# A change to a kernel

A Trainium2 kernel in raw Bass. Each change is traced through the code before it is run; then its result is given, and at the end why.

## The inputs

From the reference program:

~~~python
kernel_name = 'mk_seq_preln_d1_jaxref_r8_246a9d'
~~~

The reference program's inputs, by name, type and shape:

~~~text
L0_attn_x: float32 [4, 256, 256]
L0_attn_w_attn: float32 [256, 768]
L0_attn_b_attn: float32 [768]
L0_attn_w_proj: float32 [256, 256]
L0_attn_b_proj: float32 [256]
L0_ffn_router_w: float32 [64, 256]
L0_ffn_w1: float32 [64, 96, 256]
L0_ffn_v1: float32 [64, 96, 256]
L0_ffn_w2: float32 [64, 96, 256]
~~~

## The kernel

This version passes the check below. Parts that the changes do not touch are left out, as marked.

~~~python
from contextlib import ExitStack
import concourse.bass as bass
from concourse import mybir
F32 = mybir.dt.float32
BF16 = mybir.dt.bfloat16
F16 = mybir.dt.float16
U32 = mybir.dt.uint32
ALU = mybir.AluOpType
ACT = mybir.ActivationFunctionType
AX = mybir.AxisListType
P = 128
B, T, C = 4, 256, 256
H, D = 16, 16
E, TOPK, F, CAP = 64, 8, 96, 32
KC = C // P
HT = T // P
NT = B * HT
HG = 8
NU = B * H // HG
PARTS = [(0, 0), (0, 1), (1, 0), (1, 1), (0, 2), (2, 0)]
KP = D * len(PARTS)
EPS = 1e-5
SCALE = D ** -0.5
MASKED = -1e30
EG = P // CAP
NG = E // EG
ROW = C + E
NTOK = B * T
TS = P // B
FINISH = [2, 3, 0, 1]
W2S = 9
PIECES = 6
STP = 3
WARM_UP = 11
BATCH = {"project": lambda s: (s - 4) // 2 if s % 2 == 0 and s >= 4 else None,
         "router": lambda s: (s - 5) // 2 if s % 2 and s >= 5 else None,
         "weights": lambda s: (s - 6) // 2 if s % 2 == 0 and s >= 6 else None}
N_PACK = 1 + len(PARTS) + sum(pq > pk for pq, pk in PARTS)
ATTN_CONSTS = 2
MOE_CONSTS = 5 + NG // 2
ALWAYS = 3
MORE = 4
AHEAD = 4
def misc_schedule():
    order = []
    for s in range(NU):
        if s:
            order.append(("negmax", s - 1))
        if BATCH["router"](s) is not None:
            order += [("xt", BATCH["router"](s)), ("logits", BATCH["router"](s))]
        if BATCH["project"](s) is not None:
            order.append(("proj", BATCH["project"](s)))
    order += [("negmax", NU - 1), ("proj", B - 2), ("xt", B - 2), ("logits", B - 2), ("proj", B - 1), ("xt", B - 1),
              ("logits", B - 1)]
    return {use: n for n, use in enumerate(order)}
def build(nc, x, wqk, bqk, wv, bv, wproj, bproj, rwt, w13, w2, out):
    with ExitStack() as ctx:
        ent = ctx.enter_context
        def sb(name, shape, dt):
            return ent(nc.sbuf_tensor(name, shape, dt))
        def sem(name):
            return ent(nc.semaphore(name))
        x_sb = sb("x_sb", [P, NT, C], F32)
        id32 = sb("id32", [P, P], F32)
        id16 = sb("id16", [P, P], BF16)
        causal = sb("causal", [P, P], BF16)
        before = sb("before", [P, 7, P], BF16)
        ones = sb("ones", [P, 4 * P], BF16)
        zero16 = sb("zero16", [P, P], BF16)
        need = sb("need", [E, 1], F32)
        need_at = sb("need_at", [E, HT * B], F32)
        digit = sb("digit", [1, 2, NG // 2], F32)
        past = sb("past", [1, 2, 2, NG // 2], F32)
        reach_f = sb("reach_f", [1, 2], F32)
        reach_i = sb("reach_i", [1, 2], U32)
        spread = sb("spread", [E, NG, P], BF16)
        tokid = sb("tokid", [P, NTOK], F16)
        w_proj = sb("w_proj", [P, KC, C], F32)
        w_rt = sb("w_rt", [P, KC, E], F32)
        b_v = sb("b_v", [P, C], F32)
        b_proj = sb("b_proj", [P, C], F32)
        b_qk = sb("b_qk", [P, 4], F32)
        stats = sb("stats", [P, B, HT, 6], F32)
        mv = sb("mv", [P, B, HT, 2], F32)
        ve = sb("ve", [P, B, HT], F32)
        rstd = sb("rstd", [P, B, HT], F32)
        mhalf = sb("mhalf", [P, HT], F32)
        sel = sb("sel", [P, NT, E], BF16)
        slot_c = sb("slot_c", [P, 2], F32)
        pc = sb("pc", [P, EG], F32)
        eq4 = sb("eq4", [P, EG], F32)
        cnt = sb("cnt", [P, HT, NG], F32)
        tok_n = sb("tok_n", [P, NG], F32)
# ... lines 94 to 115 left out
        def place(name, shape, dt, offset=None):
            n = size[dt]
            for d in shape[1:]:
                n *= d
            n = (n + 31) // 32 * 32
            if offset is None:
                offset = at[0]
                at[0] += n
                assert at[0] <= top, (name, at[0], top)
            return nc.alloc_sbuf_tensor_at(name, shape, dt, offset=offset)
        rows_at = at[0]
        rows = place("rows", [P, NT, ROW], F32)
        x_tok = nc.alloc_sbuf_tensor_at("x_tok", [P, NT, C], F32, offset=rows_at)
        W13B, W2B = EG * KC * 2 * F * 4, EG * C * 4
        w13_at, w2_at = {}, {}
# ... lines 131 to 137 left out
        vz_at = at[0]
        vz = place("vz", [P, NT, H, 32], F32)
        for n in range(4):
            w2_at[5 + n] = vz_at + n * W2B
# ... lines 142 to 149 left out
        res = place("res", [P, 2, 4, T], F32)
        a_end = at[0] = max(at[0], a_at + 5 * W13B + W2B)
        free_chunks = min(3, (top - a_end) // W13B)
        for n in range(5):
# ... lines 154 to 176 left out
        xrow = nc.dram_tensor("xrow", [NTOK, ROW], F32, kind="Internal").ap()
        ps = [ent(nc.psum_tensor(f"pair{n}", [P, 1024], F32)) for n in range(4)]
        def bank(n):
            return ps[n // 2][:, (n % 2) * 512:(n % 2) * 512 + 512]
# ... lines 181 to 183 left out
        ones_ready, slotc_ready = sem("ones_ready"), sem("slotc_ready")
        v_ones, id_ready, attn_const, moe_const = sem("v_ones"), sem("id_ready"), sem("attn_const"), sem("moe_const")
        var_ready, rstd_ready, xn_ready = sem("var_ready"), sem("rstd_ready"), sem("xn_ready")
        xt_ps, xt_ready = sem("xt_ps"), sem("xt_ready")
# ... lines 188 to 202 left out
        rows_out = [sem(f"rows_out{b}") for b in range(B)]
        need_ready, need_ps, need_in, x_tok_in, zero_ready = (sem("need_ready"), sem("need_ps"), sem("need_in"),
                                                              sem("x_tok_in"), sem("zero_ready"))
        cum_ps, cumc_dve, cumc_act = sem("cum_ps"), sem("cumc_dve"), sem("cumc_act")
        spread_ps, count_dve, count_act, tok_ready = (sem("spread_ps"), sem("count_dve"), sem("count_act"),
# ... lines 208 to 215 left out
        tokn_ready = sem("tokn_ready")
        hot_ready, comb_ps, fin_ready, out_done = sem("hot_ready"), sem("comb_ps"), sem("fin_ready"), sem("out_done")
        dve_step = sem("dve_step")
        pool_step = sem("pool_step")
        MISC = misc_schedule()
        misc = bank(7)
        up_bank, down_bank = bank(4), bank(5)
        def pv_bank(u):
            return bank(6 if u < NU - 1 else 0)
        def rank_bank(g, half):
            return bank((2 if g < AHEAD and g % 2 else 6) + half)
        N_SMALL = 4 * 16
        q_of = lambda b, g, h, lo, hi, k: pack[b][0:k, h, 0, g, lo:hi]
# ... lines 229 to 231 left out
        def _(sp):
            def load_w13(g):
                sp.dma_start(w13_sb[g][:, :, :, :], w13[g]).then_inc(w13_in[g], 16)
            def load_w2(g):
                sp.dma_start(w2_sb[g % W2S][:, :, :], w2[g]).then_inc(w2_in[g], 16)
            def load_x(b):
                sp.dma_start(x_sb[:, b::B, :], x[b].rearrange("(h p) c -> p h c", p=P)).then_inc(x_in[b], 16)
            load_x(0)
            sp.dma_start(w_qk[:, :, :], wqk.rearrange("(k p) n -> p k n", p=P)).then_inc(wqk_in, 16)
# ... lines 241 to 253 left out
            for b in range(B):
                pair = spl[:, b % 2, :, :]
                for n, (pq, pk) in enumerate(PARTS):
                    if n == 0:
                        sp.wait_ge(h_ready, 4 * (b + 1))
                    if n == 1:
                        sp.wait_ge(m_ready, b + 1)
                    if n == 4:
                        sp.wait_ge(l_ready, b + 1)
                    dst = pack[b][n * D:(n + 1) * D, :, :, :, :]
                    iq, ik = 2 * pq, 2 * pk + 1
                    if ik > iq:
                        sp.dma_start(dst.rearrange("d h a g t -> d h (a g t)"),
                                     pair[:, iq:ik + 1:ik - iq, :]).then_inc(packed[b], 16)
                    else:
                        sp.dma_start(dst[:, :, 0, :, :].rearrange("d h g t -> d h (g t)"),
                                     pair[:, iq, :]).then_inc(packed[b], 16)
                        sp.dma_start(dst[:, :, 1, :, :].rearrange("d h g t -> d h (g t)"),
                                     pair[:, ik, :]).then_inc(packed[b], 16)
                if b < 3:
                    load_w13(b)
            late = list(range(3, 8))
            for s in range(1, 2 * B + 6):
                if s <= NU:
                    u = s - 1
                    sp.wait_ge(misc_free, MISC["negmax", u] + 1)
                    sp.dma_start(pack[u // 2][KP:KP + 2, :, 0, u % 2, :], nmt[:, u % 2, :])\
                      .then_inc(negrow_in[u % 2], 16)
                if s == 1:
                    for b in range(B):
                        sp.wait_ge(packed[b], 16 * N_PACK)
                    sp.wait_ge(l_ready, B)
                    sp.wait_ge(v_ready, HT * B)
                if late:
                    load_w13(late.pop(0))
                    if not late:
                        load_w2(0)
                for b in range(B):
                    if s == 2 * b + 4:
                        sp.wait_ge(st_ps, STP * (2 * b + 2))
                        load_w13(8 + 2 * b)
                        load_w13(9 + 2 * b)
                        load_w2(1 + b)
                    if s == 2 * b + 7:
                        sp.wait_ge(rows_ready, HT * (b + 1))
                        sp.dma_start(xrow.rearrange("(h s b) c -> b s h c", b=B, h=HT)[b],
                                     rows[:, b::B, :]).then_inc(rows_out[b], 16)
                if s == 2 * B + 4:
                    sp.wait_ge(pv_ps, NU)
                    for n in range(5, W2S):
                        load_w2(n)
            for b in range(B):
                sp.wait_ge(rows_out[b], 16)
            for b in range(B):
                for j in range(NT // HT):
                    sp.dma_start(x_tok[TS * b:TS * (b + 1), j::NT // HT, :],
                                 x_sb[TS * j:TS * (j + 1), b::B, :]).then_inc(x_tok_in, 16)
            for g in range(W2S, NG):
                sp.wait_ge(down_ps, g - W2S + 1)
                load_w2(g)
            for n, pair in enumerate(FINISH):
                sp.wait_ge(fin_ready, n + 1)
                for k in (2 * pair, 2 * pair + 1):
                    sp.dma_start(out[:, k * TS:(k + 1) * TS, :], x_tok[:, k, :]).then_inc(out_done, 16)
            sp.wait_ge(out_done, 16 * NT)
        @block.gpsimd
        def _(pool):
            steps = [0]
            def link(ins):
                steps[0] += 1
                ins.then_inc(pool_step, 1)
                pool.wait_ge(pool_step, steps[0])
            link(pool.memset(id32[:, :], 0.0))
            pool.affine_select(out=id32[:, :], in_=id32[:, :], compare_op=ALU.not_equal, fill=1.0, base=0,
                               pattern=[[-1, P]], channel_multiplier=1).then_inc(id_ready, 1)
            link(pool.memset(mhalf[:, :], -0.5))
            def pow_rstd(b, ready, done):
                pool.wait_ge(ready, b + 1)
                pool.tensor_tensor(out=rstd[:, b, :], in0=ve[:, b, :], in1=mhalf[:, :],
                                   op=ALU.pow).then_inc(done, 1)
            for b in range(B - 1):
                pow_rstd(b, var_ready, rstd_ready)
                if b == 0:
                    pool.memset(vz[:, 0::B, :, D:], 1.0).then_inc(v_ones, 1)
            for b in range(B):
                pool.wait_ge(m_ready, b + 1)
                if b >= 2:
                    pool.wait_ge(packed[b - 2], 16 * N_PACK)
                pool.tensor_tensor(out=spl[:, b % 2, 4:6, :].rearrange("p a n -> p (a n)"),
                                   in0=res[:, b % 2, :, :].rearrange("p m t -> p (m t)"),
                                   in1=spl[:, b % 2, 2:4, :].rearrange("p a n -> p (a n)"),
                                   op=ALU.subtract).then_inc(l_ready, 1)
                if b == 0:
                    pow_rstd(B - 1, var_ready, rstd_ready)
                    for n in range(1, B):
                        pool.memset(vz[:, n::B, :, D:], 1.0).then_inc(v_ones, 1)
                pool.wait_ge(xn_ready, HT * (b + 1))
                if b == 0:
                    pool.wait_ge(small_in, N_SMALL)
                for t in range(HT):
                    pool.tensor_tensor(out=x_sb[:, t * B + b, :], in0=x_sb[:, t * B + b, :], in1=b_proj[:, :],
                                       op=ALU.add).then_inc(xb_ready, 1)
                if b == 1:
                    link(pool.memset(id16[:, :], 0.0))
                    pool.affine_select(out=id16[:, :], in_=id16[:, :], compare_op=ALU.not_equal, fill=1.0, base=0,
                                       pattern=[[-1, P]], channel_multiplier=1).then_inc(attn_const, 1)
                    link(pool.memset(causal[:, :], 0.0))
                    pool.affine_select(out=causal[:, :], in_=causal[:, :], compare_op=ALU.is_ge, fill=MASKED, base=0,
                                       pattern=[[-1, P]], channel_multiplier=1).then_inc(attn_const, 1)
            def causal_zero(n):
                pool.wait_ge(exp_done, n + 1)
                buf, j = n % (2 * STP), n % STP
                v = pt[:, buf, :].rearrange("p (h t) -> p h t", t=T if j < 2 else P)[:, :, 0:P]
                pool.affine_select(out=v, in_=v, compare_op=ALU.is_ge, fill=0.0, base=0,
                                   pattern=[[0, 4 if j < 2 else 8], [1, P]], channel_multiplier=-1)\
                    .then_inc(causal_done, 1)
            def moe_consts(part):
                if part == 0:
                    link(pool.memset(before[:, :, :], 1.0))
                    pool.affine_select(out=before[:, 0:3, :], in_=before[:, 0:3, :], compare_op=ALU.is_gt, fill=0.0,
                                       base=0, pattern=[[0, 3], [1, P]], channel_multiplier=-1).then_inc(moe_const, 1)
                    pool.affine_select(out=before[:, 3:7, :], in_=before[:, 3:7, :], compare_op=ALU.is_ge, fill=0.0,
                                       base=0, pattern=[[0, 4], [1, P]], channel_multiplier=-1).then_inc(moe_const, 1)
                elif part == 1:
                    link(pool.memset(spread[:, :, :], 0.0))
                elif part == 2:
                    pool.affine_select(out=spread[:, :, :].rearrange("e g (q c) -> e g q c", q=EG),
                                       in_=spread[:, :, :].rearrange("e g (q c) -> e g q c", q=EG),
                                       compare_op=ALU.not_equal, fill=1.0, base=0,
                                       pattern=[[-EG, NG], [-1, EG], [0, CAP]], channel_multiplier=1)\
                        .then_inc(moe_const, 1)
                elif part == 3:
                    pool.iota(tokid[:, :].rearrange("p (k b s) -> p k b s", k=NT, b=B),
                              pattern=[[P, NT], [1, B], [B, TS]], base=0, channel_multiplier=0,
                              allow_small_or_imprecise_dtypes=True).then_inc(moe_const, 1)
                elif part == 4:
                    pool.memset(zero16[:, :], 0.0).then_inc(zero_ready, 1)
                    for n in range(NG // 2):
                        pool.memset(digit[:, :, n], 4.0 ** n).then_inc(moe_const, 1)
                    link(pool.memset(eq4[:, :], 1.0))
                    link(pool.affine_select(out=eq4[:, :], in_=eq4[:, :], compare_op=ALU.is_ge, fill=0.0, base=0,
                                            pattern=[[-CAP, EG]], channel_multiplier=1))
                    link(pool.affine_select(out=eq4[:, :], in_=eq4[:, :], compare_op=ALU.is_ge, fill=0.0,
                                            base=CAP - 1, pattern=[[CAP, EG]], channel_multiplier=-1))
                    link(pool.iota(pc[:, :], pattern=[[-CAP, EG]], base=0, channel_multiplier=1,
                                   allow_small_or_imprecise_dtypes=True))
                    pool.tensor_tensor(out=pc[:, :], in0=pc[:, :], in1=eq4[:, :], op=ALU.mult)\
                        .then_inc(moe_const, 1)
            for s in range(1, NU):
                if s == 2:
                    causal_zero(0)
                if s >= 2:
                    causal_zero(STP * (s - 2) + 1)
                    causal_zero(STP * (s - 2) + 2)
                if s > 1:
                    causal_zero(STP * (s - 1))
                if BATCH["project"](s) is not None:
                    pow_rstd(BATCH["project"](s), var2_ready, rstd2_ready)
                if s >= 3:
                    moe_consts(s - 3)
            for n in range(STP * (NU - 2) + 1, STP * NU - 1):
                causal_zero(n)
            pow_rstd(B - 2, var2_ready, rstd2_ready)
            causal_zero(STP * NU - 1)
            pow_rstd(B - 1, var2_ready, rstd2_ready)
            def gather(g):
                if g % 2 == 0:
                    pool.wait_ge(tok_ready, g // 2 + 1)
                if g == 0:
                    for b in range(B):
                        pool.wait_ge(rows_out[b], 16)
                if g >= 4:
                    pool.wait_ge(xg_ps, g - 3)
                    pool.wait_ge(gate_ready, g - 3)
                pool.indirect_dma_start(out=grow[:, g % 4, :], out_offset=None, in_=xrow,
                                        in_offset=bass.IndirectOffsetOnAxis(ap=tok_i[:, g:g + 1], axis=0))\
                    .then_inc(row_in[g % 4], 16)
            for g in range(NG):
                gather(g)
        @block.scalar
        def _(act):
            def copy_xt(b):
                act.wait_ge(xt_ps, b + 1)
                if b >= 2:
                    act.wait_ge(v_ps, b - 1)
                act.activation(xnt[:, b % 2, :, :].rearrange("p k t -> p (k t)"), bank(b % 2),
                               ACT.Copy).then_inc(xt_ready, 1)
            copy_xt(0)
# ... lines 442 to 455 left out
            def exp_piece(n):
                act.wait_ge(st_ps, n + 1)
                if n >= 2 * STP:
                    act.wait_ge(pv_ps, n // STP - 1)
                act.activation(pt[:, n % (2 * STP), :], ps[1 + n % 2][:, :], ACT.Exp).then_inc(exp_done, 1)
            def copy_negmax(u):
                act.wait_ge(misc_ps, MISC["negmax", u] + 1)
                if u >= 2:
                    act.wait_ge(negrow_in[u % 2], 16 * (u // 2))
                act.activation(nmt[:, u % 2, :], misc[0:2 * HG, 0:P].bitcast(BF16), ACT.Copy).then_inc(misc_free, 1)
            def copy_yv(u):
                act.wait_ge(pv_ps, u + 1)
                if u:
                    act.wait_ge(yv_ps, u)
                act.activation(yv[:, :, :].rearrange("p a t -> p (a t)"), pv_bank(u), ACT.Copy).then_inc(yv_ready, 1)
            def copy_yt(u):
                act.wait_ge(yt_ps, u + 1)
                if u >= 4:
                    act.wait_ge(misc_ps, MISC["proj", u // 2 - 2] + 1)
                act.activation(y_t[:, u // 2 % 2, u % 2, :], pv_bank(u)[:, 0:T], ACT.Copy).then_inc(yt_ready, 1)
            def copy_xn2(b):
                act.wait_ge(misc_ps, MISC["xt", b] + 1)
                act.activation(xt2[:, :, :].rearrange("p k t -> p (k t)"), misc[:, :], ACT.Copy).then_inc(misc_free, 1)
            def copy_logits(b):
                act.wait_ge(misc_ps, MISC["logits", b] + 1)
                if b:
                    act.wait_ge(sel_ready, b)
                    act.wait_ge(e_ready, 2 * HT * b)
                act.activation(lg[:, :, :].rearrange("p t e -> p (t e)"), misc[:, 0:HT * E],
                               ACT.Copy).then_inc(misc_free, 1)
            def router_exps(b):
                act.wait_ge(negm_ready, b + 1)
                if b:
                    act.wait_ge(rows_ready, HT * b)
                for t in range(HT):
                    act.activation(e8[:, t, :], m8[:, t, :], ACT.Exp, bias=negm[:, t:t + 1],
                                   accum_out=wsum[:, t:t + 1]).then_inc(e_ready, 1)
                    act.activation(ee[:, t, :], lg[:, t, :], ACT.Exp, bias=negm[:, t:t + 1]).then_inc(e_ready, 1)
            for s in range(1, NU):
# ... lines 495 to 512 left out
                if s >= 2:
                    copy_yv(s - 2)
                if router is not None and s < NU - 1:
                    router_exps(router)
            exp_piece(STP * (NU - 2) + 1)
# ... lines 518 to 533 left out
            def count(g):
                act.wait_ge(spread_ps, HT * (g + 1))
                if g:
                    act.wait_ge(count_act, g)
                act.activation(junk[:, 1, :], rank_bank(g, 1), ACT.Sign, bias=slot_c[:, 1:2], scale=-1.0,
                               accum_out=cnt[:, 1, g:g + 1]).then_inc(count_act, 1)
# ... lines 540 to 544 left out
            for g in range(NG):
# ... lines 546 to 561 left out
                if g >= 2:
                    act.wait_ge(comb_ps, g - 1)
                act.activation(y3[:, g % 2, 0, :], down_bank[:, 0:C], ACT.Copy,
                               scale=gate[:, g:g + 1]).then_inc(yh_ready, 1)
        @block.tensor
        def _(pe):
            def transpose_x(b):
                pe.wait_ge(xn_ready, HT * (b + 1))
                if b == 0:
                    pe.wait_ge(id_ready, 1)
                if b >= 2:
                    pe.wait_ge(xt_ready, b - 1)
                for t in range(HT):
                    for k in range(KC):
                        mm = pe.transpose(bank(b % 2)[:, k * T + t * P:k * T + (t + 1) * P],
                                          xn[:, b, t, k * P:(k + 1) * P], id32[:, :])
                mm.then_inc(xt_ps, 1)
            def qk(b):
                pe.wait_ge(xt_ready, b + 1)
                if b == 0:
                    pe.wait_ge(scaled, 2)
                if b >= 2:
                    pe.wait_ge(r_ready, 4 * (b - 1))
                for m in range(4):
                    for k in range(KC):
                        mm = pe.matmul(ps[1 + b % 2][:, m * T:(m + 1) * T], w_qk[:, k, m * P:(m + 1) * P],
                                       xnt[:, b % 2, k, :], start=(k == 0), stop=(k == KC - 1))
                mm.then_inc(qk_ps, 1)
            def v(b):
                if b == 0:
                    pe.wait_ge(wv_in, 16)
                if b >= 2:
                    pe.wait_ge(v_ready, HT * (b - 1))
                for t in range(HT):
                    for k in range(KC):
                        mm = pe.matmul(bank(6 + b % 2)[:, t * C:(t + 1) * C], xnt[:, b % 2, k, t * P:(t + 1) * P],
                                       w_v[:, k, :], start=(k == 0), stop=(k == KC - 1))
                mm.then_inc(v_ps, 1)
            def keep_clock(n, unused):
                for _ in range(n):
                    pe.matmul(bank(unused), ones[:, 0:P], ones[:, :], start=True, stop=True)
            pe.wait_ge(ones_ready, 1)
            keep_clock(WARM_UP, 7)
# ... lines 605 to 610 left out
            def scores(u, p):
                b, g, n = u // 2, u % 2, PIECES * u + p
                if n == 0:
                    pe.wait_ge(attn_const, ATTN_CONSTS)
                    pe.wait_ge(xt_ready, B)
                if p == 0 and g == 0:
                    pe.wait_ge(packed[b], 16 * N_PACK)
                if n >= 2:
                    pe.wait_ge(max_done, n - 1)
                nh, w, qt = (4, P, 0) if p < 2 else (2, T, 1)
                h0 = 4 * p if p < 2 else 2 * (p - 2)
                o = bank(p % 2).rearrange("q (h k) -> q h k", k=w)
                pe.matmul(o[:, :, w - P:w], id16[:, :], causal[:, :].unsqueeze(1).to_broadcast([P, nh, P]),
                          start=True, stop=False, skip_group_check=True)
                for h in range(nh):
                    mm = pe.matmul(o[:, h, :], q_of(b, g, h0 + h, qt * P, (qt + 1) * P, KP),
                                   k_of(b, g, h0 + h, 0, w, KP), start=False, stop=(h == nh - 1),
                                   skip_group_check=True)
                mm.then_inc(s_ps, 1)
            def negmax(u):
                pe.wait_ge(nmp_ready, u + 1)
                misc_wait("negmax", u)
                o = misc[0:2 * HG, 0:P].bitcast(BF16)
                for t in range(HT):
                    mm = pe.transpose(o[:, t * P:(t + 1) * P],
                                      nmp[:, u % 2, t, :, :].rearrange("p a h -> p (a h)"), id16[:, :])
                mm.then_inc(misc_ps, 1)
            def misc_wait(kind, n):
                if MISC[kind, n]:
                    pe.wait_ge(misc_free, MISC[kind, n])
                else:
                    pe.wait_ge(v_ready, HT * B)
            def scores_t(u, j):
# ... lines 644 to 652 left out
                if j < 2:
                    for h in range(4):
                        mm = pe.matmul(o[:, h * T:(h + 1) * T], k_of(b, g, 4 * j + h, 0, P, KP + 2),
                                       q_of(b, g, 4 * j + h, 0, T, KP + 2), start=True, stop=True)
                else:
                    for h in range(HG):
                        mm = pe.matmul(o[:, h * P:(h + 1) * P], k_of(b, g, h, P, T, KP + 2),
                                       q_of(b, g, h, P, T, KP + 2), start=True, stop=True)
                mm.then_inc(st_ps, 1)
            def pv(u):
# ... lines 663 to 667 left out
                elif u == NU - 1:
                    pe.wait_ge(max_done, PIECES * NU)
                else:
                    pe.wait_ge(yt_ready, u)
                for half in range(2):
                    for kt in range(HT):
                        for q in range(4):
                            h = 4 * half + q
                            buf = STP * u + (half if kt == 0 else 2)
                            n = T if kt == 0 else P
                            c0 = (q if kt == 0 else h) * n
                            mm = pe.matmul(pv_bank(u)[32 * q:32 * q + 32, half * T + kt * P:(half + 1) * T],
                                           vz[:, kt * B + b, HG * g + h, :], pt[:, buf % (2 * STP), c0:c0 + n],
                                           start=(half == 0 and kt == 0), stop=(half == 1 and kt == 1),
                                           skip_group_check=True)
                mm.then_inc(pv_ps, 1)
            def queries_on_partitions(u):
                pe.wait_ge(yv_ready, u + 1)
                for t in range(HT):
                    for half in range(2):
                        mm = pe.transpose(pv_bank(u)[:, t * T + half * P:t * T + (half + 1) * P],
                                          yv[:, half, t * P:(t + 1) * P], id32[:, :])
                mm.then_inc(yv_ps, 1)
            def dims_on_partitions(u):
                pe.wait_ge(yn_ready, u + 1)
                for t in range(HT):
                    mm = pe.transpose(pv_bank(u)[:, t * P:(t + 1) * P],
                                      yn[:, t * HG:(t + 1) * HG, :].rearrange("p h d -> p (h d)"), id32[:, :])
                mm.then_inc(yt_ps, 1)
            def project(b, t):
                if t == 0:
                    pe.wait_ge(yt_ready, 2 * b + 2)
                    misc_wait("proj", b)
                for k in range(KC):
                    mm = pe.matmul(misc[:, t * C:(t + 1) * C], y_t[:, b % 2, k, t * P:(t + 1) * P],
                                   w_proj[:, k, :], start=(k == 0), stop=(k == KC - 1))
                if t == HT - 1:
                    mm.then_inc(misc_ps, 1)
            def transpose_xn2(b):
                pe.wait_ge(xn2_ready, HT * (b + 1))
                misc_wait("xt", b)
                for t in range(HT):
                    for k in range(KC):
                        mm = pe.transpose(misc[:, k * T + t * P:k * T + (t + 1) * P],
                                          rows[:, t * B + b, k * P:(k + 1) * P], id32[:, :])
                mm.then_inc(misc_ps, 1)
            def logits(b):
                misc_wait("logits", b)
                for t in range(HT):
                    for k in range(KC):
                        mm = pe.matmul(misc[:, t * E:(t + 1) * E], xt2[:, k, t * P:(t + 1) * P], w_rt[:, k, :],
                                       start=(k == 0), stop=(k == KC - 1))
                mm.then_inc(misc_ps, 1)
            def ranks(b):
                pe.wait_ge(sel_ready, b + 1)
                if b == 0:
                    pe.wait_ge(moe_const, MOE_CONSTS)
                    pe.wait_ge(max_done, PIECES * NU)
                    pe.wait_ge(yt_ready, NU)
                in_order = before[:, 3 - b:7 - b, :].rearrange("p a t -> p (a t)")
                for half, tile, r in [(0, b, in_order), (1, b, ones[:, :]), (1, B + b, in_order)]:
                    mm = pe.matmul(bank(half)[0:E, :], sel[:, tile, :], r, start=(b == 0 and tile == b),
                                   stop=(b == B - 1 and r is in_order))
                    if b == B - 1 and r is in_order:
                        mm.then_inc(cum_ps, 1)
            for s in range(NU):
# ... lines 734 to 771 left out
            project(B - 2, 0)
            project(B - 2, 1)
            scores_t(NU - 1, 1)
            scores_t(NU - 1, 2)
            pv(NU - 2)
            pe.wait_ge(max_done, PIECES * NU)
            keep_clock(3, 1)
            queries_on_partitions(NU - 2)
            keep_clock(2, 1)
            pv(NU - 1)
            dims_on_partitions(NU - 2)
            transpose_xn2(B - 2)
            queries_on_partitions(NU - 1)
            logits(B - 2)
            dims_on_partitions(NU - 1)
            project(B - 1, 0)
            project(B - 1, 1)
            for b in range(B - 1):
                ranks(b)
            pe.wait_ge(exp_done, STP * NU)
            keep_clock(6, 4)
            transpose_xn2(B - 1)
            keep_clock(4, 4)
            logits(B - 1)
            keep_clock(7, 4)
            ranks(B - 1)
            keep_clock(4, 4)
            def spread_ranks(g):
                if AHEAD > g >= 2:
                    pe.wait_ge(count_dve, g - 1)
                    pe.wait_ge(count_act, g - 1)
                elif g >= AHEAD:
                    pe.wait_ge(count_act, g)
                for half in range(HT):
                    pe.matmul(rank_bank(g, half), spread[:, g, :], cumc[:, half * 512:(half + 1) * 512],
                              start=True, stop=True).then_inc(spread_ps, 1)
            pe.wait_ge(cumc_dve, 1)
            pe.wait_ge(cumc_act, 1)
            pe.wait_ge(misc_free, len(MISC))
            for g in range(AHEAD):
                spread_ranks(g)
            def transpose_rows(g):
                pe.wait_ge(row_in[g % 4], 16 * (g // 4 + 1))
                if g:
                    pe.wait_ge(hh_ready, g)
                for k in range(KC):
                    mm = pe.transpose(up_bank[:, k * P:(k + 1) * P], grow[:, g % 4, k * P:(k + 1) * P], id32[:, :])
                mm.then_inc(xg_ps, 1)
            def part(g, n, tiles):
                for t in tiles:
                    mm = pe.matmul(bank(t // 2)[:, (t % 2) * C:(t % 2 + 1) * C], onehot[:, g % 2, t * P:(t + 1) * P],
                                   y3[:, g % 2, n, :], start=False, stop=(g == NG - 1 and n == 2),
                                   skip_group_check=True)
                    if n == 2 and t < ALWAYS and (t == ALWAYS - 1 or g == NG - 1):
                        mm.then_inc(comb_ps, 1)
            def combine(g, n):
                if n == 0:
                    pe.wait_ge(hot_ready, g + 1)
                    pe.wait_ge(yh_ready, g + 1)
                elif n == 1:
                    pe.wait_ge(ym_ready, g + 1)
                else:
                    pe.wait_ge(yl_ready, g + 1)
                    word, place = reach[g // (NG // 2)], 4 ** (g % (NG // 2))
                    with pe.If((word & 3 * place) > 0):
                        for m in range(3):
                            part(g, m, range(ALWAYS, MORE))
                        with pe.If((word & 2 * place) > 0):
                            for m in range(3):
                                part(g, m, range(MORE, NT))
                part(g, n, range(ALWAYS))
            pe.wait_ge(need_ready, 1)
            pe.transpose(bank(0)[0:1, 0:E], need[:, :], id32[0:E, 0:E]).then_inc(need_ps, 1)
            pe.wait_ge(count_dve, AHEAD)
            pe.wait_ge(count_act, AHEAD)
            pe.wait_ge(zero_ready, 1)
            for n in (2, 3, 1):
                pe.matmul(bank(n), zero16[:, :], ones[:, :], start=True, stop=False, skip_group_check=True)
            keep_clock(6, 4)
            transpose_rows(0)
            for g in range(NG + 1):
                if g < NG:
                    pe.wait_ge(xg_ready, g + 1)
                    pe.wait_ge(w13_in[g], 16)
                    for k in range(KC):
                        for q in range(EG):
                            mm = pe.matmul(up_bank[q * CAP:(q + 1) * CAP, 0:2 * F],
                                           xgt[:, g % 2, k, q * CAP:(q + 1) * CAP], w13_sb[g][:, q, k, :],
                                           start=(k == 0), stop=(k == KC - 1))
                    mm.then_inc(up_ps, 1)
                    if g + AHEAD < NG:
                        spread_ranks(g + AHEAD)
                if g:
                    combine(g - 1, 0)
                if g < NG:
                    pe.wait_ge(hh_ready, g + 1)
                    if g:
                        pe.wait_ge(yr_ready, g)
                    pe.transpose(down_bank[0:F, 0:P], hh[:, :], id32[:, :]).then_inc(ht_ps, 1)
                if g:
                    combine(g - 1, 1)
                if g + 1 < NG:
                    transpose_rows(g + 1)
                if g < NG:
                    pe.wait_ge(ht_ready, g + 1)
                    pe.wait_ge(w2_in[g], 16)
                    for q in range(EG):
                        mm = pe.matmul(down_bank[q * CAP:(q + 1) * CAP, 0:C], ht[:, g % 2, q * CAP:(q + 1) * CAP],
                                       w2_sb[g % W2S][:, q, :], start=True, stop=True)
                    mm.then_inc(down_ps, 1)
                if g == 0:
                    pe.wait_ge(need_in, 1)
                    pe.matmul(bank(0), zero16[:, :], ones[:, :], start=True, stop=False, skip_group_check=True)
                    reach = [pe.value_load(reach_i[0:1, w:w + 1]) for w in range(2)]
                if g:
                    combine(g - 1, 2)
        @block.vector
        def _(dve):
            steps = [0]
            def link(ins):
                steps[0] += 1
                ins.then_inc(dve_step, 1)
                dve.wait_ge(dve_step, steps[0])
            def moments(b):
                for t in range(HT):
                    ins = dve.bn_stats(stats[:, b, t, :], x_sb[:, t * B + b, :])
                    if t == HT - 1:
                        link(ins)
                for t in range(HT):
                    ins = dve.bn_aggr(mv[:, b, t, :], stats[:, b, t, :])
                    if t == HT - 1:
                        link(ins)
                return dve.tensor_scalar(ve[:, b, :], mv[:, b, :, 1], EPS, None, ALU.add)
            def moments1(b):
                dve.wait_ge(x_in[b], 16)
                moments(b).then_inc(var_ready, 1)
            def norm1(b):
                dve.wait_ge(rstd_ready, b + 1)
                for t in range(HT):
                    dve.tensor_scalar(xn[:, b, t, :], x_sb[:, t * B + b, :], mv[:, b, t, 0:1],
                                      rstd[:, b, t:t + 1], ALU.subtract, ALU.mult).then_inc(xn_ready, 1)
            dve.memset(ones[:, :], 1.0).then_inc(ones_ready, 1)
# ... lines 914 to 942 left out
            def row_max(u, p):
                n = PIECES * u + p
                dve.wait_ge(s_ps, n + 1)
                w, qt = (P, 0) if p < 2 else (T, 1)
                h0, nh = (4 * p, 4) if p < 2 else (2 * (p - 2), 2)
                dve.tensor_reduce(nm[:, u % 2, qt, h0:h0 + nh], bank(p % 2).rearrange("q (h k) -> q h k", k=w),
                                  AX.X, ALU.max, negate=True).then_inc(max_done, 1)
            def negmax_parts(u):
                dve.wait_ge(max_done, PIECES * (u + 1))
                if u >= 2:
                    dve.wait_ge(misc_ps, MISC["negmax", u - 2] + 1)
                link(dve.tensor_copy(nmp[:, u % 2, :, 0, :], nm[:, u % 2, :, :]))
                dve.tensor_tensor(nmp[:, u % 2, :, 1, :], nm[:, u % 2, :, :], nmp[:, u % 2, :, 0, :],
                                  ALU.subtract).then_inc(nmp_ready, 1)
            def over_sums(u):
                dve.wait_ge(yv_ps, u + 1)
                if u == NU - 1:
                    dve.wait_ge(yt_ps, u)
                y = pv_bank(u).rearrange("p (h a) -> p h a", a=2 * D)
                link(dve.reciprocal(rden[:, :].unsqueeze(2), y[:, :, D:D + 1]))
                dve.tensor_tensor(yn[:, :, :], y[:, :, 0:D], rden[:, :].unsqueeze(2).to_broadcast([P, HT * HG, D]),
                                  ALU.mult).then_inc(yn_ready, 1)
            def residual(b):
                dve.wait_ge(misc_ps, MISC["proj", b] + 1)
                dve.wait_ge(xb_ready, HT * (b + 1))
                dve.tensor_tensor(x_sb[:, b::B, :], misc.rearrange("p (t c) -> p t c", t=HT), x_sb[:, b::B, :],
                                  ALU.add).then_inc(misc_free, 1)
                dve.wait_ge(misc_free, MISC["proj", b] + 1)
                moments(b).then_inc(var2_ready, 1)
            def norm2(b):
                dve.wait_ge(rstd2_ready, b + 1)
                for t in range(HT):
                    dve.tensor_scalar(rows[:, t * B + b, 0:C], x_sb[:, t * B + b, :], mv[:, b, t, 0:1],
                                      rstd[:, b, t:t + 1], ALU.subtract, ALU.mult).then_inc(xn2_ready, 1)
            def choose(b):
                dve.wait_ge(misc_free, MISC["logits", b] + 1)
                if b:
                    dve.wait_ge(e_ready, 2 * HT * b)
                dve.max(m8[:, 0, :], lg[:, 0, :])
                link(dve.max(m8[:, 1, :], lg[:, 1, :]))
                dve.tensor_scalar(negm[:, :], m8[:, :, 0], -1.0, None, ALU.mult).then_inc(negm_ready, 1)
                dve.match_replace(lr[:, 0, :], m8[:, 0, :], lg[:, 0, :], -3.0e38)
                link(dve.match_replace(lr[:, 1, :], m8[:, 1, :], lg[:, 1, :], -3.0e38))
                dve.tensor_tensor(sel[:, b::B, :], lr[:, :, :], lg[:, :, :], ALU.not_equal).then_inc(sel_ready, 1)
            def expert_weights(b):
                dve.wait_ge(e_ready, 2 * HT * (b + 1))
                dve.wait_ge(sel_ready, b + 1)
                link(dve.reciprocal(wrec[:, :], wsum[:, :]))
                for t in range(HT):
                    dve.scalar_tensor_tensor(out=rows[:, t * B + b, C:ROW], in0=ee[:, t, :], scalar=wrec[:, t:t + 1],
                                             in1=sel[:, t * B + b, :], op0=ALU.mult,
                                             op1=ALU.mult).then_inc(rows_ready, 1)
# ... lines 995 to 1015 left out
            over_sums(NU - 2)
            dve.wait_ge(moe_const, MOE_CONSTS)
            link(dve.tensor_reduce(slot_c[:, 0:1], pc[:, :], AX.X, ALU.add))
            dve.tensor_scalar(slot_c[:, 1:2], slot_c[:, 0:1], 0.5, None, ALU.add).then_inc(slotc_ready, 1)
# ... lines 1020 to 1026 left out
            def count(g):
                dve.wait_ge(spread_ps, HT * g + 1)
                if g:
                    dve.wait_ge(count_dve, g)
                dve.tensor_scalar(junk[:, 0, :], rank_bank(g, 0), slot_c[:, 0:1], 0.0, ALU.is_le, ALU.add,
                                  accum_out=cnt[:, 0, g:g + 1]).then_inc(count_dve, 1)
            def tokens(g):
                dve.wait_ge(count_act, g + 2)
                dve.wait_ge(count_dve, g + 2)
                both = cnt[:, 0, g:g + 2]
                link(dve.scalar_tensor_tensor(out=both, in0=cnt[:, 1, g:g + 2], scalar=0.5, in1=both,
                                              op0=ALU.mult, op1=ALU.add))
                dve.tensor_scalar(tok_i[:, g:g + 2], both, NTOK / 4, NTOK - 1.0, ALU.add, ALU.min)\
                    .then_inc(tok_ready, 1)
                dve.tensor_scalar(tok_n[:, g:g + 2], both, NTOK / 4, None, ALU.add).then_inc(tokn_ready, 1)
            def later_tokens(g):
                dve.wait_ge(count_act, g + 2)
                dve.tensor_scalar(tok_n[:, g:g + 2], cnt[:, 1, g:g + 2], 0.5, NTOK / 2, ALU.mult, ALU.add)\
                    .then_inc(tokn_ready, 1)
                dve.wait_ge(tokn_ready, g // 2 + 1)
                dve.tensor_scalar(tok_i[:, g:g + 2], tok_n[:, g:g + 2], NTOK - 1.0, None, ALU.min)\
                    .then_inc(tok_ready, 1)
            def token_tiles_needed():
                dve.wait_ge(cumc_act, 1)
                dve.wait_ge(cumc_dve, 1)
                ends = cumc[:, :].rearrange("e (h b j s) -> e h b j s", h=HT, b=B, s=TS)[:, :, B - 1, :, TS - 1]
                dve.tensor_scalar(need_at[:, :].rearrange("e (h j) -> e h j", h=HT), ends, float(CAP), 0.0,
                                  ALU.is_lt, ALU.add, accum_out=need[:, :]).then_inc(need_ready, 1)
            def reach_of_slot_tiles():
                dve.wait_ge(need_ps, 1)
                link(dve.tensor_reduce(past[:, 0, :, :], bank(0)[0:1, 0:E].rearrange("p (w g q) -> p w g q", w=2, q=EG),
                                       AX.X, ALU.max))
                link(dve.scalar_tensor_tensor(out=past[:, 1, :, :], in0=past[:, 0, :, :], scalar=float(MORE), in1=digit[:, :, :],
                                              op0=ALU.is_ge, op1=ALU.mult))
                link(dve.scalar_tensor_tensor(out=past[:, 0, :, :], in0=past[:, 0, :, :], scalar=float(ALWAYS), in1=digit[:, :, :],
                                              op0=ALU.is_ge, op1=ALU.mult))
                link(dve.tensor_tensor(past[:, 0, :, :], past[:, 0, :, :], past[:, 1, :, :], ALU.add))
                link(dve.tensor_reduce(reach_f[:, :], past[:, 0, :, :], AX.X, ALU.add))
                dve.tensor_scalar(reach_i[:, :], reach_f[:, :], 0.0, None, ALU.add).then_inc(need_in, 1)
            dve.wait_ge(cum_ps, 1)
            dve.tensor_scalar(cumc[:, 0:512], bank(0)[0:E, :], 2.0 * CAP, None, ALU.min).then_inc(cumc_dve, 1)
            for g in range(AHEAD):
                count(g)
                if g % 2:
                    tokens(g - 1)
                if g == 1:
                    token_tiles_needed()
            reach_of_slot_tiles()
            def take_rows(g):
                dve.wait_ge(row_in[g % 4], 16 * (g // 4 + 1))
                link(dve.tensor_tensor(g4[:, :], grow[:, g % 4, C + EG * g:C + EG * (g + 1)], eq4[:, :], ALU.mult))
                dve.tensor_reduce(gate[:, g:g + 1], g4[:, :], AX.X, ALU.add).then_inc(gate_ready, 1)
                dve.wait_ge(xg_ps, g + 1)
                if g >= 2:
                    dve.wait_ge(up_ps, g - 1)
                dve.tensor_copy(xgt[:, g % 2, :, :].rearrange("p k t -> p (k t)"), up_bank[:, 0:KC * P])\
                    .then_inc(xg_ready, 1)
            def third_part(g):
                dve.wait_ge(ym_ready, g + 1)
                dve.tensor_tensor(y3[:, g % 2, 2, :], yr[:, :], y3[:, g % 2, 1, :], ALU.subtract)\
                    .then_inc(yl_ready, 1)
            take_rows(0)
            for g in range(NG):
                dve.wait_ge(sil_ready, g + 1)
                if g:
                    dve.wait_ge(ht_ps, g)
                dve.tensor_tensor(hh[:, :], up_bank[:, F:2 * F], sil[:, :], ALU.mult).then_inc(hh_ready, 1)
                if g:
                    third_part(g - 1)
                dve.wait_ge(tokn_ready, g // 2 + 1)
                if g >= 2:
                    dve.wait_ge(comb_ps, g - 1)
                dve.tensor_scalar(onehot[:, g % 2, :], tokid[:, :], tok_n[:, g:g + 1], None, ALU.is_equal)\
                    .then_inc(hot_ready, 1)
                if g + 1 < NG:
                    take_rows(g + 1)
                dve.wait_ge(yh_ready, g + 1)
                if g:
                    dve.wait_ge(yl_ready, g)
                dve.scalar_tensor_tensor(out=yr[:, :], in0=down_bank[:, 0:C], scalar=gate[:, g:g + 1],
                                         in1=y3[:, g % 2, 0, :], op0=ALU.mult, op1=ALU.subtract)\
                    .then_inc(yr_ready, 1)
                dve.wait_ge(yr_ready, g + 1)
                dve.tensor_copy(y3[:, g % 2, 1, :], yr[:, :]).then_inc(ym_ready, 1)
                if g % 2 and g + AHEAD < NG:
                    later_tokens(g + AHEAD - 1)
            third_part(NG - 1)
            dve.wait_ge(x_tok_in, 16 * NT * B // HT)
            for n, pair in enumerate(FINISH):
                dve.wait_ge(comb_ps, NG + max(0, n - 1))
                dve.tensor_tensor(x_tok[:, 2 * pair:2 * pair + 2, :], bank(pair).rearrange("p (t c) -> p t c", t=2),
                                  x_tok[:, 2 * pair:2 * pair + 2, :], ALU.add).then_inc(fin_ready, 1)
_INS = ["x", "wqk", "bqk", "wv", "bv", "wproj", "bproj", "rwt", "w13", "w2"]
def kernel(L0_attn_x, L0_attn_w_attn, L0_attn_b_attn, L0_attn_w_proj, L0_attn_b_proj, L0_ffn_router_w, L0_ffn_w1,
           L0_ffn_v1, L0_ffn_w2):
    import numpy as np
    import concourse.bacc as bacc
    from concourse.bass_utils import run_bass_kernel_spmd
    def a(v):
        return np.ascontiguousarray(v)
    qk = np.asarray(L0_attn_w_attn)[:, :2 * C].reshape(C, 2, 2, HG, D).transpose(0, 1, 2, 4, 3).reshape(C, 2 * C)
    bqk = np.asarray(L0_attn_b_attn)[:2 * C].reshape(4, HG, D).transpose(2, 1, 0).reshape(P, 4)
    w1 = np.asarray(L0_ffn_w1).reshape(NG, EG, F, KC, P)
    v1 = np.asarray(L0_ffn_v1).reshape(NG, EG, F, KC, P)
    w13 = np.concatenate([w1, v1], axis=2).transpose(0, 4, 1, 3, 2)
    w2 = np.asarray(L0_ffn_w2).reshape(NG, EG, F, C).transpose(0, 2, 1, 3)
    host = {
        "x": a(L0_attn_x), "wqk": a(qk), "bqk": a(bqk), "wv": a(np.asarray(L0_attn_w_attn)[:, 2 * C:]),
        "bv": a(np.asarray(L0_attn_b_attn)[2 * C:]), "wproj": a(L0_attn_w_proj), "bproj": a(L0_attn_b_proj),
        "rwt": a(np.asarray(L0_ffn_router_w).T), "w13": a(w13), "w2": a(w2),
    }
    nc = bacc.Bacc("TRN2", target_bir_lowering=False, num_devices=1)
    args = [nc.dram_tensor(f"in_{n}", host[n].shape, mybir.dt.from_np(host[n].dtype), kind="ExternalInput").ap()
            for n in _INS]
    out = nc.dram_tensor("out_0", (B, T, C), F32, kind="ExternalOutput").ap()
    build(nc, *args, out)
    r = run_bass_kernel_spmd(nc, [{f"in_{n}": host[n] for n in _INS}], core_ids=[0])
    return r.results[0]["out_0"]
~~~

## The check

Each version is built for the chip and then run in the instruction-level simulator with its race detector on. The run must end, and the outputs must be finite and agree with the reference within bounds. A version can fail by a data race, a semaphore race, a deadlock, NaN or inf, wrong values, a read of memory that it has not written, or a refusal by the build. The simulator fills memory that was never written with NaN and refuses most reads of bytes that still belong to an earlier tile.

## Change 1, to the kernel above

~~~diff
--- before.py
+++ after.py
@@ -27,7 +27,8 @@
 ROW = C + E
 NTOK = B * T
 TS = P // B
-FINISH = [2, 3, 0, 1]
+FINISH = [2, 3, 1, 0]
+APART = 1
 W2S = 9
 PIECES = 6
 STP = 3
@@ -37,7 +38,7 @@
          "weights": lambda s: (s - 6) // 2 if s % 2 == 0 and s >= 6 else None}
 N_PACK = 1 + len(PARTS) + sum(pq > pk for pq, pk in PARTS)
 ATTN_CONSTS = 2
-MOE_CONSTS = 5 + NG // 2
+MOE_CONSTS = 4 + NT // 2 + NG // 2
 ALWAYS = 3
 MORE = 4
 AHEAD = 4
@@ -305,17 +306,25 @@
             for b in range(B):
                 sp.wait_ge(rows_out[b], 16)
             for b in range(B):
-                for j in range(NT // HT):
-                    sp.dma_start(x_tok[TS * b:TS * (b + 1), j::NT // HT, :],
-                                 x_sb[TS * j:TS * (j + 1), b::B, :]).then_inc(x_tok_in, 16)
+                for k in range(NT):
+                    first, step = (TS * k, 1) if k // 2 == APART else (2 * TS * (k // 2) + k % 2, 2)
+                    sp.dma_start(x_tok[b::B, k, :],
+                                 x_sb[first % P:first % P + step * (TS - 1) + 1:step, first // P * B + b, :])\
+                        .then_inc(x_tok_in, 16)
             for g in range(W2S, NG):
                 sp.wait_ge(down_ps, g - W2S + 1)
                 load_w2(g)
             for n, pair in enumerate(FINISH):
                 sp.wait_ge(fin_ready, n + 1)
-                for k in (2 * pair, 2 * pair + 1):
-                    sp.dma_start(out[:, k * TS:(k + 1) * TS, :], x_tok[:, k, :]).then_inc(out_done, 16)
-            sp.wait_ge(out_done, 16 * NT)
+                rows_out_of = out[:, 2 * TS * pair:2 * TS * (pair + 1), :]
+                if pair == APART:
+                    for j in range(2):
+                        sp.dma_start(rows_out_of[:, TS * j:TS * (j + 1), :].rearrange("b s c -> s b c"),
+                                     x_tok[:, 2 * pair + j, :]).then_inc(out_done, 16)
+                else:
+                    sp.dma_start(rows_out_of.rearrange("b (s j) c -> s b (j c)", j=2),
+                                 x_tok[:, 2 * pair:2 * pair + 2, :].rearrange("p j c -> p (j c)")).then_inc(out_done, 16)
+            sp.wait_ge(out_done, 16 * (NT // 2 + 1))
         @block.gpsimd
         def _(pool):
             steps = [0]
@@ -383,9 +392,11 @@
                                        pattern=[[-EG, NG], [-1, EG], [0, CAP]], channel_multiplier=1)\
                         .then_inc(moe_const, 1)
                 elif part == 3:
-                    pool.iota(tokid[:, :].rearrange("p (k b s) -> p k b s", k=NT, b=B),
-                              pattern=[[P, NT], [1, B], [B, TS]], base=0, channel_multiplier=0,
-                              allow_small_or_imprecise_dtypes=True).then_inc(moe_const, 1)
+                    for pair in range(NT // 2):
+                        tile, step = (TS * B, B) if pair == APART else (B, 2 * B)
+                        pool.iota(tokid[:, 2 * P * pair:2 * P * (pair + 1)].rearrange("p (j s b) -> p j s b", j=2, b=B),
+                                  pattern=[[tile, 2], [step, TS], [1, B]], base=2 * P * pair, channel_multiplier=0,
+                                  allow_small_or_imprecise_dtypes=True).then_inc(moe_const, 1)
                 elif part == 4:
                     pool.memset(zero16[:, :], 0.0).then_inc(zero_ready, 1)
                     for n in range(NG // 2):
@@ -822,7 +833,7 @@
                     mm = pe.matmul(bank(t // 2)[:, (t % 2) * C:(t % 2 + 1) * C], onehot[:, g % 2, t * P:(t + 1) * P],
                                    y3[:, g % 2, n, :], start=False, stop=(g == NG - 1 and n == 2),
                                    skip_group_check=True)
-                    if n == 2 and t < ALWAYS and (t == ALWAYS - 1 or g == NG - 1):
+                    if n == 2 and t < ALWAYS and (t == tiles[-1] or g == NG - 1):
                         mm.then_inc(comb_ps, 1)
             def combine(g, n):
                 if n == 0:
@@ -839,7 +850,7 @@
                         with pe.If((word & 2 * place) > 0):
                             for m in range(3):
                                 part(g, m, range(MORE, NT))
-                part(g, n, range(ALWAYS))
+                part(g, n, range(ALWAYS) if g < NG - 1 else [*range(2, ALWAYS), 0, 1])
             pe.wait_ge(need_ready, 1)
             pe.transpose(bank(0)[0:1, 0:E], need[:, :], id32[0:E, 0:E]).then_inc(need_ps, 1)
             pe.wait_ge(count_dve, AHEAD)
@@ -1111,9 +1122,9 @@
                 if g % 2 and g + AHEAD < NG:
                     later_tokens(g + AHEAD - 1)
             third_part(NG - 1)
-            dve.wait_ge(x_tok_in, 16 * NT * B // HT)
-            for n, pair in enumerate(FINISH):
-                dve.wait_ge(comb_ps, NG + max(0, n - 1))
+            dve.wait_ge(x_tok_in, 16 * NT * B)
+            for pair in FINISH:
+                dve.wait_ge(comb_ps, NG + 2 if pair == 0 else NG)
                 dve.tensor_tensor(x_tok[:, 2 * pair:2 * pair + 2, :], bank(pair).rearrange("p (t c) -> p t c", t=2),
                                   x_tok[:, 2 * pair:2 * pair + 2, :], ALU.add).then_inc(fin_ready, 1)
 _INS = ["x", "wqk", "bqk", "wv", "bv", "wproj", "bproj", "rwt", "w13", "w2"]
~~~

### Trace

1. The diff, hunk by hunk.
   - `FINISH` becomes `[2, 3, 1, 0]`, and `APART = 1` is new.
   - `MOE_CONSTS` becomes `4 + NT // 2 + NG // 2`, a threshold on `moe_const`.
   - The `x_tok` loads on SP become 32 DMAs with stepped partitions. The `out` stores become one per pair, two for pair 1, and the `out_done` total changes.
   - Part 3 of `moe_consts` becomes four iotas into `tokid`.
   - In `part`, the `comb_ps` increment tests `tiles[-1]`.
   - In `combine`, the last group visits tiles 2, 0, 1, in banks 1 and 0.
   - On the vector engine, the `x_tok_in` total and the `comb_ps` thresholds change.

2. `MOE_CONSTS`. NT = 8 and NG = 16, so the new value is 4 + 4 + 8 = 16. Increments: part 0 gives 2, part 1 gives 0, part 2 gives 1, part 3 now gives 4, part 4 gives 8 `digit` memsets plus 1 for `pc`. The sum is 16. Parts 0 to 4 run at s = 3 to 7, inside `range(1, NU)` with NU = 8. The printed waits, in `ranks` and before `slot_c`, use the total and are reachable. `tokid` is read by the vector engine after its own `dve.wait_ge(moe_const, MOE_CONSTS)`, so all four iotas are ordered before `onehot`.

3. What `tokid` holds. `xrow` is filled as `(h s b)`, so a token id is 4 × position + b. For pair 0 the iota gives 4j + 8s + b: position 2s + j, column 128j + 4s + b. For pair 1 the base is 256 and the values are 256 + 128j + 4s + b: position 64 + 32j + s. For pair 3 the base is 768, with positions 192 + 2s + j; the last value is 768 + 4 + 248 + 3 = 1023. The 256 columns of each view split as 2 × 32 × 4, and the four views cover 1024. Every value is an integer below 1024, exact in F16. The instruction keeps three free dims, and GPSIMD writes SBUF only.

4. Does `x_tok` put the same token on the same partition? The one-hot column within a tile becomes the output partition, hence 4s + b. The load writes `x_tok[b::B, k, :]`, partition b + 4s.
   - k = 0: first 0, step 2, rows 0 to 62 of `x_sb` tile b. k = 1: first 1, rows 1 to 63. Positions 2s + j, matching step 3.
   - k = 2: first 64, step 1, rows 64 to 95. k = 3: first 96, rows 96 to 127. Positions 64 + 32j + s, matching.
   - k = 4: first 128, so row 0 of tile 4 + b. k = 7: first 193, so row 65, and the slice stop is 65 + 62 + 1 = 128, within bounds.
   
   Both sides have 32 rows by 256. The partition step sits in dim 0, where the DMA page of the Trainium skill puts partition movement; the exact one-row step is stated on the SBUF page only for compute engines.

5. Are these loads ordered? `x_tok` lies over `rows`. SP first waits for all four `rows_out[b]`, each behind `rows_ready`; that follows `expert_weights`, itself behind the logits, the ScalarE copy and the TensorE transposes of `rows`. So the last readers and writers of `rows` precede. `x_sb` had its last write in `residual`, earlier on the vector queue and waited on via `var2_ready`/`rstd2_ready` before `norm2`. All 128 partitions and 8 tiles get written: 4 × 32 rows per tile. The total is 32 × 16 = 512, and the wait is 16 × 8 × 4 = 512. Only the full total is waited for, so DMAs finishing out of order cannot satisfy it early.

6. Does the skip logic still hold with interleaved tiles? `need` counts 32-position blocks whose cumulative count stays below CAP. A value of 3 or more runs tile 3; 4 or more runs tiles 4 to 7. Interleaving pair 0 mixes blocks 0 and 1, both in tiles 0 and 1, always run. Pair 1 keeps blocks 2 and 3 apart, which the boundary ALWAYS = 3 requires. Pairs 2 and 3 mix only within blocks 4 to 7, run together. No needed token falls into a skipped tile.

7. `comb_ps`. For g < 15, `tiles` is `range(3)`, so n = 2 increments once, at t = 2: 15 increments by the end of g = 14. The conditional lists contain only t ≥ 3, so `t < ALWAYS` blocks an increment there. At g = 15, n = 2, the order is tile 2 (16), tile 0 (17), tile 1 (18). Waits on `comb_ps` by `g - 1` inside the loop reach at most 14, unaffected.

8. Can the vector engine read a bank still being written? Order is pairs 2, 3, 1, then 0. At 16, tile 2 is finished; the conditional blocks for tiles 3 to 7 were issued before it, and matmuls complete in program order according to the TensorE page of the Trainium skill. Banks 2, 3 and 1 are therefore final. The matmuls still running write tiles 0 and 1, both bank 0. Pair 0 waits for 18, after tile 1. A first thought that bank 1 might need 18 as in the old order fails, because tile 2 now leads. Accumulation into banks uses `start=False`, so reordering tiles clears no bits.

9. Output stores. For pair 1, j = 0 and 1, the destination is `s b c`, 32 × 4 × 256, against partitions 4s + b: position 64 + 32j + s, correct. For the others, `b (s j) c -> s b (j c)` gives 32 × 4 × 512; j and c have strides 256 and 1, so they merge. Source row 4s + b holds j then c: position 64 × pair + 2s + j, correct. A 3-D DRAM side against a 2-D SBUF side also occurs in the old store, with equal element counts. Is the total met? 1 + 1 + 2 + 1 = 5 DMAs, and the wait is 16 × 5. `fin_ready` rises in `FINISH` order on the vector engine, and SP walks the same list, so each store follows its own add; the adds still to come touch other columns.

10. Weighing. `scores_t` and other partly omitted lines are not touched by the diff. Layouts agree across `tokid`, `x_tok` and `out`, and the counts 16, 512, 18 and 80 all match their increments. The riskiest new access is the early read of bank 1 at `NG`; it is closed by the order `[*range(2, ALWAYS), 0, 1]` and in-order matmul completion. The stepped DMA patterns carry a small remaining build risk. The forecast is a pass.

Verdict before the run: it passes the check (chance of passing: 92 in 100).

### Result

The version passed the check.

## Why change 1 passed

A near version failed with a data race:

~~~text
PsumBankConflict: PSUM bank conflict (core 0): DVE READ(pair0) and the earlier PE WRITE(pair0) both use PSUM bank 1, partitions 0-31, and nothing orders them: the earlier instruction is PE instruction #1114 and engine DVE is only synchronized with PE instructions through #1113.
Prior Instruction I-2847 :  PE Matmult out=[dt.float32@pair0_set+512:[[1024, 128], [1, 256]]] in=[dt.bfloat16@y3_96_set+1280:[[1536, 128], [1, 256]], dt.bfloat16@onehot_90_set+1280:[[2048, 128], [1, 128]]] start_tensor_calc=False stop_tensor_calc=True tile_size=(128, 128) tile_position=(0, 0)  update:S[comb_ps]++1
[cut]
~~~

From that version to this one:

~~~diff
--- before.py
+++ after.py
@@ -834,5 +834,5 @@
                                    y3[:, g % 2, n, :], start=False, stop=(g == NG - 1 and n == 2),
                                    skip_group_check=True)
-                    if n == 2 and t < ALWAYS and (t == ALWAYS - 1 or g == NG - 1):
+                    if n == 2 and t < ALWAYS and (t == tiles[-1] or g == NG - 1):
                         mm.then_inc(comb_ps, 1)
             def combine(g, n):
@@ -851,5 +851,5 @@
                             for m in range(3):
                                 part(g, m, range(MORE, NT))
-                part(g, n, range(ALWAYS))
+                part(g, n, range(ALWAYS) if g < NG - 1 else [*range(2, ALWAYS), 0, 1])
             pe.wait_ge(need_ready, 1)
             pe.transpose(bank(0)[0:1, 0:E], need[:, :], id32[0:E, 0:E]).then_inc(need_ps, 1)
@@ -1124,6 +1124,6 @@
             third_part(NG - 1)
             dve.wait_ge(x_tok_in, 16 * NT * B)
-            for n, pair in enumerate(FINISH):
-                dve.wait_ge(comb_ps, NG + max(0, n - 1))
+            for pair in FINISH:
+                dve.wait_ge(comb_ps, NG + 2 if pair == 0 else NG)
                 dve.tensor_tensor(x_tok[:, 2 * pair:2 * pair + 2, :], bank(pair).rearrange("p (t c) -> p t c", t=2),
                                   x_tok[:, 2 * pair:2 * pair + 2, :], ALU.add).then_inc(fin_ready, 1)
~~~

The easiest place to break is the vector engine's final add, which reads a bank that the last matmuls are still filling. `FINISH = [2, 3, 1, 0]` reads pair 1, that is bank 1, before pair 0. Bank 1's last write is the matmul of tile 2.

In the near version the last group ran `range(ALWAYS)`, so tiles 0, 1 and 2 raised `comb_ps` to 16, 17 and 18. With `NG + max(0, n - 1)`, pair 1 stood at n = 2 and waited for 17, the increment of tile 1. The message shows the gap: output `pair0_set+512` is bank 1, and `onehot_90_set+1280` is 1024 + 256, tile 2 of an odd group. The vector engine was synchronized only through #1113, while the matmul is #1114.

`[*range(2, ALWAYS), 0, 1]` makes tile 2 raise the count to 16, which `NG` waits for. Tiles 0 and 1 then write only bank 0, read at `NG + 2`.

The message gives the rule: nothing orders the two uses of one bank. The PSUM page says a chip raises a collision error for such overlapping accesses; a chip was not run. The original kernel was protected by `FINISH = [2, 3, 0, 1]`, under which pair 1 waited for 18.

The trace in hindsight. The forecast was right. Step 8 decided it, resting on the counts in step 7: 15 after g = 14, then 16 for tile 2, 17 for tile 0 and 18 for tile 1. It even raised the near version's fault, that bank 1 might need 18, and closed it by the new tile order.

The recounted totals hold: 2 + 0 + 1 + 4 + 8 + 1 = 16, 32 × 16 = 512, and 5 × 16 = 80.

The build doubt left in step 10 about stepped DMA patterns is settled by the pass, for the build and simulator. The partly omitted `scores_t` carried no weight in the trace.

To carry over. When a change reorders the final reads of PSUM banks guarded by one counting semaphore, recount which matmul's increment each threshold stands for, and check that the last writer of that bank is at or before it.
